# Order of the sync-engine loads (context blocks and FFN weight chunks) in the fused keys/values and ternary-weight phase

A Trainium2 kernel in raw Bass, reviewed for correctness before it was run.

## The reference

~~~python
import numpy as np
import jax
import jax.numpy as jnp
def _softmax(x, axis=-1):
    return jax.nn.softmax(x, axis=axis)
def _gelu(x):
    return jax.nn.gelu(x, approximate=True)
def _silu(x):
    return jax.nn.silu(x)
def _sigmoid(x):
    return jax.nn.sigmoid(x)
def _layernorm(x, axis=-1, eps=1e-05):
    m = jnp.mean(x, axis=axis, keepdims=True)
    v = jnp.var(x, axis=axis, keepdims=True)
    return (x - m) / jnp.sqrt(v + eps)
def _scatter_add(tgt, idx, src, axis=0):
    return tgt.at[idx].add(src)
def _segment_sum(src, seg, n):
    return jax.ops.segment_sum(src, seg, n)
kernel_name = 'mk_xattn_ffn_d2_seqx_r4_890416'
def setup_inputs(seed: int=0):
    np.random.seed(seed)
    _w = jnp.asarray
    def _rec_inputs():
        import jax
        import jax.numpy as jnp
        _rk = jax.random.key(seed)
        x = -0.0005207 + 1.001 * jax.random.normal(jax.random.fold_in(_rk, 1), (8, 256, 512), jnp.float32)
        _lenS = 256 - jax.random.randint(jax.random.fold_in(_rk, 7), (8,), 0, max(1, 256 // 4) + 1, jnp.int32)
        _lenS2 = 256 - jax.random.randint(jax.random.fold_in(_rk, 8), (8,), 0, max(1, 256 // 4) + 1, jnp.int32)
        _ctx_2048P = jax.random.normal(jax.random.fold_in(_rk, 12), (8, 16, 512), jnp.float32)
        _ctx_2048c = jax.random.dirichlet(jax.random.fold_in(_rk, 512), 0.3 * jnp.ones((16,), jnp.float32), (8, 256))
        _ctx_2048t = jnp.einsum('bsk,bkd->bsd', _ctx_2048c, _ctx_2048P)
        _ctx_2048t = _ctx_2048t * jax.lax.rsqrt(jnp.mean(jnp.square(_ctx_2048t)) + 1e-12) * 0.953939
        ctx_2048 = -5.72187e-05 + 0.999849 * (_ctx_2048t + 0.3 * jax.random.normal(jax.random.fold_in(_rk, 612), (8, 256, 512), jnp.float32))
        _validS = jnp.arange(256)[None, :] < _lenS[:, None]
        _validS2 = jnp.arange(256)[None, :] < _lenS2[:, None]
        _causal = jnp.tril(jnp.ones((256, 256), dtype=bool))
        mask_BxSx4224_bf0 = jnp.logical_not(jnp.ones((8, 256, 1056), dtype=bool))
        mask_1xSxS2_ff0 = jnp.where(jnp.ones((1, 256, 256), dtype=bool), 0.0, -1000000000.0).astype(jnp.float32)
        return (x, ctx_2048, mask_BxSx4224_bf0, mask_1xSxS2_ff0)
    x, ctx_2048, mask_BxSx4224_bf0, mask_1xSxS2_ff0 = _rec_inputs()
    def _L0_xattn_setup():
        import jax, jax.numpy as jnp
        import numpy as np
        import math
        DIM = 512
        B, Q_LEN, KV_LEN = (8, 128, 1024)
        key = jax.random.key(seed)
        ks = jax.random.split(key, 8)
        x = jax.random.normal(ks[0], (B, Q_LEN, DIM), dtype=jnp.float32)
        mask = jnp.zeros((B, Q_LEN, KV_LEN + Q_LEN), dtype=bool)
        k_cache = jax.random.normal(ks[1], (B, KV_LEN, DIM), dtype=jnp.float32)
        v_cache = jax.random.normal(ks[2], (B, KV_LEN, DIM), dtype=jnp.float32)
        scale = 1.0 / math.sqrt(DIM)
        wq = jax.random.normal(ks[3], (DIM, DIM), dtype=jnp.float32) * scale
        wk = jax.random.normal(ks[4], (DIM, DIM), dtype=jnp.float32) * scale
        wv = jax.random.normal(ks[5], (DIM, DIM), dtype=jnp.float32) * scale
        wo = jax.random.normal(ks[6], (DIM, DIM), dtype=jnp.float32) * scale
        return {'x': x, 'mask': mask, 'k_cache': k_cache, 'v_cache': v_cache, 'wq': wq, 'wk': wk, 'wv': wv, 'wo': wo}
    _L0_xattn_all = _L0_xattn_setup()
    _L0_xattn_in = {k: v for k, v in _L0_xattn_all.items() if k in ('wq', 'wk', 'wv', 'wo')}
    del _L0_xattn_all
    def _L0_ffn_setup():
        import jax, jax.numpy as jnp
        import numpy as np
        D_MODEL = 512
        HIDDEN = 4 * D_MODEL
        B, S = (2, 1024)
        def bit_linear(x, w, b):
            gamma_x = jnp.clip(jnp.max(jnp.abs(x), axis=-1, keepdims=True), 1e-05, None)
            scale_x = 127.0 / gamma_x
            x_dq = jnp.clip(jnp.round(x * scale_x), -128.0, 127.0) / scale_x
            x_ste = x + jax.lax.stop_gradient(x_dq - x)
            gamma_w = jnp.clip(jnp.mean(jnp.abs(w)), 1e-05, None)
            w_dq = jnp.clip(jnp.round(w / gamma_w), -1.0, 1.0) * gamma_w
            w_ste = w + jax.lax.stop_gradient(w_dq - w)
            return jnp.einsum('bsd,hd->bsh', x_ste, w_ste) + b
        key = jax.random.key(seed)
        ks = jax.random.split(key, 7)
        std = 0.02
        return {'x': jax.random.normal(ks[0], (B, S, D_MODEL), dtype=jnp.float32), 'gate_w': jax.random.normal(ks[1], (HIDDEN, D_MODEL), dtype=jnp.float32) * std, 'gate_b': jnp.zeros((HIDDEN,), dtype=jnp.float32), 'val_w': jax.random.normal(ks[2], (HIDDEN, D_MODEL), dtype=jnp.float32) * std, 'val_b': jnp.zeros((HIDDEN,), dtype=jnp.float32), 'out_w': jax.random.normal(ks[3], (D_MODEL, HIDDEN), dtype=jnp.float32) * std, 'out_b': jnp.zeros((D_MODEL,), dtype=jnp.float32)}
    _L0_ffn_all = _L0_ffn_setup()
    _L0_ffn_in = {k: v for k, v in _L0_ffn_all.items() if k in ('gate_w', 'gate_b', 'val_w', 'val_b', 'out_w', 'out_b')}
    del _L0_ffn_all
    def _L1_xattn_setup():
        import jax, jax.numpy as jnp
        import numpy as np
        H = 512
        NH = 16
        NKV = 4
        HD = 128
        GROUPS = NH // NKV
        EPS = 1e-06
        B, S, SE = (1, 512, 1024)
        def _rmsnorm(x, w, eps=EPS):
            xf = x.astype(jnp.float32)
            var = jnp.mean(xf * xf, axis=-1, keepdims=True)
            return (xf * jax.lax.rsqrt(var + eps)).astype(x.dtype) * w
        key = jax.random.key(seed)
        ks = jax.random.split(key, 12)
        sc = 0.02
        return {'hidden_states': jax.random.normal(ks[0], (B, S, H), jnp.float32), 'encoder_hidden_states': jax.random.normal(ks[1], (B, SE, H), jnp.float32), 'attention_mask': jnp.zeros((B, S, SE), jnp.float32), 'Wq': jax.random.normal(ks[2], (H, NH * HD), jnp.float32) * sc, 'bq': jax.random.normal(ks[3], (NH * HD,), jnp.float32) * sc, 'Wk': jax.random.normal(ks[4], (H, NKV * HD), jnp.float32) * sc, 'bk': jax.random.normal(ks[5], (NKV * HD,), jnp.float32) * sc, 'Wv': jax.random.normal(ks[6], (H, NKV * HD), jnp.float32) * sc, 'bv': jax.random.normal(ks[7], (NKV * HD,), jnp.float32) * sc, 'Wo': jax.random.normal(ks[8], (NH * HD, H), jnp.float32) * sc, 'qn_w': jnp.ones((HD,), jnp.float32), 'kn_w': jnp.ones((HD,), jnp.float32)}
    _L1_xattn_all = _L1_xattn_setup()
    _L1_xattn_in = {k: v for k, v in _L1_xattn_all.items() if k in ('Wq', 'bq', 'Wk', 'bk', 'Wv', 'bv', 'Wo', 'qn_w', 'kn_w')}
    del _L1_xattn_all
    def _L1_ffn_setup():
        import jax, jax.numpy as jnp
        import numpy as np
        B, S, H, I, E, TOP_K, NS = (2, 512, 512, 352, 8, 2, 2)
        SI = I * NS
        INIT = 0.02
        key = jax.random.key(seed)
        ks = jax.random.split(key, 9)
        f32 = jnp.float32
        return {'hidden_states': jax.random.normal(ks[0], (B, S, H), f32), 'router_w': jax.random.normal(ks[1], (E, H), f32) * INIT, 'gate_w': jax.random.normal(ks[2], (E, H, I), f32) * INIT, 'up_w': jax.random.normal(ks[3], (E, H, I), f32) * INIT, 'down_w': jax.random.normal(ks[4], (E, I, H), f32) * INIT, 's_gate_w': jax.random.normal(ks[5], (H, SI), f32) * INIT, 's_gate_b': jnp.zeros((SI,), f32), 's_up_w': jax.random.normal(ks[6], (H, SI), f32) * INIT, 's_up_b': jnp.zeros((SI,), f32), 's_down_w': jax.random.normal(ks[7], (SI, H), f32) * INIT, 's_down_b': jnp.zeros((H,), f32)}
    _L1_ffn_all = _L1_ffn_setup()
    _L1_ffn_in = {k: v for k, v in _L1_ffn_all.items() if k in ('router_w', 'gate_w', 'up_w', 'down_w', 's_gate_w', 's_gate_b', 's_up_w', 's_up_b', 's_down_w', 's_down_b')}
    del _L1_ffn_all
    return {'x': x, 'ctx_2048': ctx_2048, 'mask_BxSx4224_bf0': mask_BxSx4224_bf0, 'mask_1xSxS2_ff0': mask_1xSxS2_ff0, 'L0_xattn_wq': _L0_xattn_in['wq'], 'L0_xattn_wk': _L0_xattn_in['wk'], 'L0_xattn_wv': _L0_xattn_in['wv'], 'L0_xattn_wo': _L0_xattn_in['wo'], 'L0_ffn_gate_w': _L0_ffn_in['gate_w'], 'L0_ffn_gate_b': _L0_ffn_in['gate_b'], 'L0_ffn_val_w': _L0_ffn_in['val_w'], 'L0_ffn_val_b': _L0_ffn_in['val_b'], 'L0_ffn_out_w': _L0_ffn_in['out_w'], 'L0_ffn_out_b': _L0_ffn_in['out_b'], 'L1_xattn_Wq': _L1_xattn_in['Wq'], 'L1_xattn_bq': _L1_xattn_in['bq'], 'L1_xattn_Wk': _L1_xattn_in['Wk'], 'L1_xattn_bk': _L1_xattn_in['bk'], 'L1_xattn_Wv': _L1_xattn_in['Wv'], 'L1_xattn_bv': _L1_xattn_in['bv'], 'L1_xattn_Wo': _L1_xattn_in['Wo'], 'L1_xattn_qn_w': _L1_xattn_in['qn_w'], 'L1_xattn_kn_w': _L1_xattn_in['kn_w'], 'L1_ffn_router_w': _L1_ffn_in['router_w'], 'L1_ffn_gate_w': _L1_ffn_in['gate_w'], 'L1_ffn_up_w': _L1_ffn_in['up_w'], 'L1_ffn_down_w': _L1_ffn_in['down_w'], 'L1_ffn_s_gate_w': _L1_ffn_in['s_gate_w'], 'L1_ffn_s_gate_b': _L1_ffn_in['s_gate_b'], 'L1_ffn_s_up_w': _L1_ffn_in['s_up_w'], 'L1_ffn_s_up_b': _L1_ffn_in['s_up_b'], 'L1_ffn_s_down_w': _L1_ffn_in['s_down_w'], 'L1_ffn_s_down_b': _L1_ffn_in['s_down_b']}
def reference(x, ctx_2048, mask_BxSx4224_bf0, mask_1xSxS2_ff0, L0_xattn_wq, L0_xattn_wk, L0_xattn_wv, L0_xattn_wo, L0_ffn_gate_w, L0_ffn_gate_b, L0_ffn_val_w, L0_ffn_val_b, L0_ffn_out_w, L0_ffn_out_b, L1_xattn_Wq, L1_xattn_bq, L1_xattn_Wk, L1_xattn_bk, L1_xattn_Wv, L1_xattn_bv, L1_xattn_Wo, L1_xattn_qn_w, L1_xattn_kn_w, L1_ffn_router_w, L1_ffn_gate_w, L1_ffn_up_w, L1_ffn_down_w, L1_ffn_s_gate_w, L1_ffn_s_gate_b, L1_ffn_s_up_w, L1_ffn_s_up_b, L1_ffn_s_down_w, L1_ffn_s_down_b):
    import jax
    import jax.numpy as jnp
    def _L0_xattn_ref(x, mask, k_cache, v_cache, wq, wk, wv, wo):
        import jax, jax.numpy as jnp
        import numpy as np
        import math
        DIM = 512
        B, Q_LEN, KV_LEN = (8, 128, 1024)
        q = jnp.einsum('bsd,ed->bse', x, wq)
        k_new = jnp.einsum('bsd,ed->bse', x, wk)
        v_new = jnp.einsum('bsd,ed->bse', x, wv)
        k = jnp.concatenate([k_cache, k_new], axis=1)
        v = jnp.concatenate([v_cache, v_new], axis=1)
        scale = 1.0 / math.sqrt(q.shape[-1])
        scores = jnp.einsum('bqd,bkd->bqk', q, k) * scale
        attn = jax.nn.softmax(scores, axis=-1)
        out = jnp.einsum('bqk,bkd->bqd', attn, v)
        return jnp.einsum('bqd,ed->bqe', out, wo)
    def _L0_ffn_ref(x, gate_w, gate_b, val_w, val_b, out_w, out_b):
        import jax, jax.numpy as jnp
        import numpy as np
        D_MODEL = 512
        HIDDEN = 4 * D_MODEL
        B, S = (2, 1024)
        def bit_linear(x, w, b):
            gamma_x = jnp.clip(jnp.max(jnp.abs(x), axis=-1, keepdims=True), 1e-05, None)
            scale_x = 127.0 / gamma_x
            x_dq = jnp.clip(jnp.round(x * scale_x), -128.0, 127.0) / scale_x
            x_ste = x + jax.lax.stop_gradient(x_dq - x)
            gamma_w = jnp.clip(jnp.mean(jnp.abs(w)), 1e-05, None)
            w_dq = jnp.clip(jnp.round(w / gamma_w), -1.0, 1.0) * gamma_w
            w_ste = w + jax.lax.stop_gradient(w_dq - w)
            return jnp.einsum('bsd,hd->bsh', x_ste, w_ste) + b
        gate = jax.nn.silu(bit_linear(x, gate_w, gate_b))
        val = bit_linear(x, val_w, val_b)
        return bit_linear(gate * val, out_w, out_b)
    def _L1_xattn_ref(hidden_states, encoder_hidden_states, attention_mask, Wq, bq, Wk, bk, Wv, bv, Wo, qn_w, kn_w):
        import jax, jax.numpy as jnp
        import numpy as np
        H = 512
        NH = 16
        NKV = 4
        HD = 128
        GROUPS = NH // NKV
        EPS = 1e-06
        B, S, SE = (1, 512, 1024)
        def _rmsnorm(x, w, eps=EPS):
            xf = x.astype(jnp.float32)
            var = jnp.mean(xf * xf, axis=-1, keepdims=True)
            return (xf * jax.lax.rsqrt(var + eps)).astype(x.dtype) * w
        b, s, _ = hidden_states.shape
        se = encoder_hidden_states.shape[1]
        q = (hidden_states @ Wq + bq).reshape(b, s, NH, HD).transpose(0, 2, 1, 3)
        k = (encoder_hidden_states @ Wk + bk).reshape(b, se, NKV, HD).transpose(0, 2, 1, 3)
        v = (encoder_hidden_states @ Wv + bv).reshape(b, se, NKV, HD).transpose(0, 2, 1, 3)
        k = jnp.repeat(k, GROUPS, axis=1)
        v = jnp.repeat(v, GROUPS, axis=1)
        q = _rmsnorm(q, qn_w)
        k = _rmsnorm(k, kn_w)
        scale = 1.0 / np.sqrt(HD).astype(np.float32)
        scores = jnp.einsum('bhsd,bhed->bhse', q, k) * scale
        scores = scores + attention_mask[:, None, :, :]
        probs = jax.nn.softmax(scores.astype(jnp.float32), axis=-1).astype(q.dtype)
        out = jnp.einsum('bhse,bhed->bhsd', probs, v)
        out = out.transpose(0, 2, 1, 3).reshape(b, s, NH * HD)
        return out @ Wo
    def _L1_ffn_ref(hidden_states, router_w, gate_w, up_w, down_w, s_gate_w, s_gate_b, s_up_w, s_up_b, s_down_w, s_down_b):
        import jax, jax.numpy as jnp
        import numpy as np
        B, S, H, I, E, TOP_K, NS = (2, 512, 512, 352, 8, 2, 2)
        SI = I * NS
        INIT = 0.02
        b, s, h = hidden_states.shape
        x = hidden_states.reshape(-1, h)
        T = x.shape[0]
        num_experts = router_w.shape[0]
        logits = x @ router_w.T
        probs = jax.nn.softmax(logits.astype(jnp.float32), axis=-1)
        topk_w, topk_idx = jax.lax.top_k(probs, TOP_K)
        topk_w = topk_w / jnp.sum(topk_w, axis=-1, keepdims=True)
        combine = jnp.zeros((T, num_experts), probs.dtype)
        combine = combine.at[jnp.arange(T)[:, None], topk_idx].add(topk_w)
        def expert_step(acc, ws):
            gw, uw, dw, ce = ws
            out = jax.nn.silu(x @ gw) * (x @ uw) @ dw
            return (acc + ce[:, None].astype(out.dtype) * out, None)
        moe_out, _ = jax.lax.scan(expert_step, jnp.zeros_like(x), (gate_w, up_w, down_w, combine.T))
        shared = jax.nn.silu(x @ s_gate_w + s_gate_b) * (x @ s_up_w + s_up_b) @ s_down_w + s_down_b
        return (moe_out + shared).reshape(b, s, h)
    x = x + _L0_xattn_ref(_layernorm(x, axis=-1), mask_BxSx4224_bf0, ctx_2048, ctx_2048, L0_xattn_wq, L0_xattn_wk, L0_xattn_wv, L0_xattn_wo)
    x = x + _L0_ffn_ref(_layernorm(x, axis=-1), L0_ffn_gate_w, L0_ffn_gate_b, L0_ffn_val_w, L0_ffn_val_b, L0_ffn_out_w, L0_ffn_out_b)
    x = x + _L1_xattn_ref(_layernorm(x, axis=-1), ctx_2048, mask_1xSxS2_ff0, L1_xattn_Wq, L1_xattn_bq, L1_xattn_Wk, L1_xattn_bk, L1_xattn_Wv, L1_xattn_bv, L1_xattn_Wo, L1_xattn_qn_w, L1_xattn_kn_w)
    x = x + _L1_ffn_ref(_layernorm(x, axis=-1), L1_ffn_router_w, L1_ffn_gate_w, L1_ffn_up_w, L1_ffn_down_w, L1_ffn_s_gate_w, L1_ffn_s_gate_b, L1_ffn_s_up_w, L1_ffn_s_up_b, L1_ffn_s_down_w, L1_ffn_s_down_b)
    return x
_drawn_inputs = setup_inputs
def setup_inputs(seed=0):
    import zlib
    import numpy as np
    out = dict(_drawn_inputs(seed))
    spreads = {'L0_ffn_gate_b': (0.0, 0.8),
     'L0_ffn_val_b': (0.0, 0.659),
     'L0_ffn_out_b': (0.0, 0.1),
     'L1_xattn_qn_w': (1.0, 0.6),
     'L1_xattn_kn_w': (1.0, 0.6),
     'L1_ffn_s_gate_b': (0.0, 0.651),
     'L1_ffn_s_up_b': (0.0, 0.677),
     'L1_ffn_s_down_b': (0.0, 0.1)}
    factors = {'L1_xattn_bq': 8.0, 'L1_xattn_bk': 8.0, 'L1_xattn_bv': 3.264}
    for name, (base, spread) in spreads.items():
        noise = np.random.default_rng([zlib.crc32(name.encode()), seed]).standard_normal(out[name].shape)
        drawn = base * np.exp(spread * noise) if base else spread * noise
        out[name] = jnp.asarray(drawn.astype(out[name].dtype))
    for name, factor in factors.items():
        out[name] = (out[name] * factor).astype(out[name].dtype)
    return out
~~~

## The kernel before

This version deadlocked:

~~~text
DeadlockException: Deadlock detected!
simulate(): machine quiescent with 10 timeline(s) still parked — deadlock:
  core 0 I-1198: parked on SemWait { wait: SyncWait { sync_type: semaphore, id: 143, ant_name: Some("kv_min"), wait_mode: sem_ge_imm, wait_value: Some(8), wait_reg: None }, receive_overhead_ns: 0 }
  core 0 I-1255: parked on SemWait { wait: SyncWait { sync_type: semaphore, id: 114, ant_name: Some("kv_ctxT_hi"), wait_mode: sem_ge_imm, wait_value: Some(10), wait_reg: None }, receive_overhead_ns: 35 }
  core 0 I-1257: parked on DeviceAcquire { device: Engine { engine: Pool, component: WAIT_STAGE }, role: OTHER, parts: DeviceParts { mask: 65535, mode: 0 } }
  core 0 I-1398: parked on SemWait { wait: SyncWait { sync_type: semaphore, id: 112, ant_name: Some("kv_ctxT0_loaded"), wait_mode: sem_ge_imm, wait_value: Some(33), wait_reg: None }, receive_overhead_ns: 4 }
  core 0 I-1712: parked on SemWait { wait: SyncWait { sync_type: semaphore, id: 142, ant_name: Some("kv_scaled"), wait_mode: sem_ge_imm, wait_value: Some(8), wait_reg: None }, receive_overhead_ns: 7 }
  core 0 I-1714: parked on DeviceAcquire { device: Engine { engine: DVE, component: WAIT_STAGE }, role: OTHER, parts: DeviceParts { mask: 65535, mode: 0 } }
  core 0 I-1716: parked on DeviceAcquire { device: Engine { engine: DVE, component: WAIT_STAGE }, role: OTHER, parts: DeviceParts { mask: 65535, mode: 0 } }
[cut]
~~~

Parts that the change does not touch are left out, as marked.

~~~python
from contextlib import ExitStack
import concourse.bass as bass
from concourse import mybir
ALU = mybir.AluOpType
ACT = mybir.ActivationFunctionType
AX = mybir.AxisListType
F32 = mybir.dt.float32
F32R = mybir.dt.float32r
BF16 = mybir.dt.bfloat16
U32 = mybir.dt.uint32
P = 128
D = 512
KD = D // P
ROUND = 12582912.0
LN_EPS = 1e-5
def at(count):
    return count + 1
class Phase(ExitStack):
    def __init__(self, nc):
        super().__init__()
        self.nc, self.semaphores, self.from_zero = nc, [], []
    def semaphore(self, name):
        self.semaphores.append(self.nc.alloc_semaphore(name=name))
        return self.semaphores[-1]
    def queue_semaphore(self, name):
        self.from_zero.append(self.nc.alloc_semaphore(name=name))
# ... lines 27 to 34 left out
class Pair:
    def __init__(self, ctx, nc, name, shape):
        self.hi = ctx.enter_context(nc.sbuf_tensor(name + "_hi", shape, F32R))
        self.lo = ctx.enter_context(nc.sbuf_tensor(name + "_lo", shape, F32R))
# ... lines 39 to 58 left out
class Flow:
    def __init__(self, ctx, nc, name):
        self.mm = ctx.semaphore(name + "_product")
        self.hi = ctx.semaphore(name + "_hi_written")
        self.lo = ctx.semaphore(name + "_lo_written")
# ... lines 64 to 70 left out
def attention0(nc, banks, X, eps, ident, x_dram, ctx_dram, ctxT_dram, w_dram, B, S, ahead, wk1_dram):
    T = B * S // P
    QT = S // P
    KT = 2 * QT
    SCALE = float(D) ** -0.5
    with Phase(nc) as ctx:
        def sb(name, shape, dt=F32):
            return ctx.enter_context(nc.sbuf_tensor("a0_" + name, shape, dt))
        def sem(name):
            return ctx.semaphore("a0_" + name)
# ... lines 81 to 84 left out
        W = [pair(n, [P, KD, D]) for n in ("wq", "wk", "wv", "wo")]
# ... lines 86 to 95 left out
        V = pair("V", [P, KT, D])
# ... lines 97 to 138 left out
        def _(pool):
            def context(i):
                pool.wait_ge(s_cThi, at(i + 1))
                pool.tensor_tensor(kT.lo[:, :, 0:S], cTraw[:], f32(kT.hi[:, :, 0:S]), ALU.subtract).then_inc(s_cTlo, 1)
                pool.wait_ge(s_chi, at(i + 1))
                pool.tensor_tensor(V.lo[:, 0:QT, :], craw[:], f32(V.hi[:, 0:QT, :]), ALU.subtract).then_inc(s_clo, 1)
            context(0)
            pool.wait_ge(s_whi, at(4))
            pool.tensor_tensor(wo.lo[:], wraw[1][:], f32(wo.hi[:]), ALU.subtract).then_inc(s_wolo, 1)
            with pool.Fori(1, B) as i:
                context(i)
        @block.scalar
        def _(act):
# ... lines 152 to 275 left out
                    dve.tensor_tensor(pT.lo[:, :, dst], bank[4 + t][:].rearrange("p (k s) -> p k s", k=KT),
                                      f32(pT.hi[:, :, dst]), ALU.subtract).then_inc(pt.lo, 1)
                if more:
                    keys(i + 1)
                for m in range(2):
                    dve.wait_ge(o.hi, at(i * 2 + m + 1))
                    dve.tensor_tensor(oT.lo[:, 2 * m:2 * m + 2, :],
                                      bank[2 + m][:].rearrange("p (k s) -> p k s", k=2),
                                      f32(oT.hi[:, 2 * m:2 * m + 2, :]), ALU.subtract).then_inc(o.lo, 1)
                if next_norm:
                    norm(i + 2)
                if more:
                    values(i + 1)
                for t in range(QT):
                    dve.wait_ge(s_proj, at(i * QT + t + 1))
                    dve.wait_ge(s_rden, at(i * QT + t + 1))
                    row = X[:, bass.ds(i * QT + t, 1), :]
                    dve.scalar_tensor_tensor(row, bank[4 + t][:].rearrange("p (a n) -> p a n", a=1),
                                             rden[:, t:t + 1], row, ALU.mult, ALU.add).then_inc(s_added, 1)
            dve.wait_ge(s_x[0], at(16))
            statistics(range(QT))
            inverse(slice(0, QT), 1)
            norm(0)
            weights(0)
            transposed_x(0)
            weights(1)
            weights(2)
            dve.wait_ge(s_x[1], at(16))
            statistics(range(QT, T))
            queries(0)
            inverse(slice(QT, T), 2)
            norm(1)
            keys(0)
            values(0)
            with dve.Fori(0, B - 2) as i:
                turn(i, True, True)
            turn(B - 2, True, False)
            turn(B - 1, False, False)
        @block.tensor
        def _(pe):
            def transpose_x(i):
                for t in range(QT):
                    pe.wait_ge(s_xn, at(i * QT + t + 1))
                    pe.wait_ge(v.lo, at(i * QT))
                    for c in range(KD):
                        last = pe.transpose(bank[6 + t][:, c * P:(c + 1) * P], xn[:, t, c * P:(c + 1) * P], ident[:])
                    last.then_inc(tr.mm, 1)
            def project_T(f, w, b0):
                for m in range(2):
                    for h in range(2):
                        e = 2 * m + h
                        for c in range(KD):
                            last = matmul3(pe, bank[b0 + m][:, h * S:(h + 1) * S],
                                           part(w, slice(None), c, slice(e * P, (e + 1) * P)),
                                           part(xT, slice(None), c), c == 0, c == KD - 1)
                    last.then_inc(f.mm, 1)
            def queries(i):
                pe.wait_ge(tr.lo, at(i * QT + QT))
                project_T(q, wq, 2)
            def keys():
                project_T(k, wk, 0)
            def values():
                for t in range(QT):
                    for c in range(KD):
                        last = matmul3(pe, bank[6 + t][:], part(xT, slice(None), c, slice(t * P, (t + 1) * P)),
                                       part(wv, slice(None), c), c == 0, c == KD - 1)
                    last.then_inc(v.mm, 1)
            def turn(i, more):
                if more:
                    transpose_x(i + 1)
                pe.wait_ge(q.lo, at(i * 2 + 2))
                pe.wait_ge(k.lo, at(i * 2 + 2))
                pe.wait_ge(s_cTlo, at(i + 1))
                for t in range(QT):
                    for c in range(KD):
                        last = matmul3(pe, bank[t][:], part(qT, slice(None), c, slice(t * P, (t + 1) * P)),
                                       part(kT, slice(None), c), c == 0, c == KD - 1)
                    last.then_inc(s_scores, 1)
                if more:
                    queries(i + 1)
                pe.wait_ge(s_added, at(i * QT))
                for t in range(QT):
                    pe.wait_ge(s_exp, at(i * QT + t + 1))
                    for c in range(KT):
                        last = pe.transpose(bank[4 + t][:, c * P:(c + 1) * P], probs[:, t, c * P:(c + 1) * P],
                                            ident[:])
                    last.then_inc(pt.mm, 1)
                if more:
                    keys()
                    pe.wait_ge(q.lo, at(i * 2 + 4))
                pe.wait_ge(pt.lo, at(i * QT + QT))
                pe.wait_ge(v.lo, at(i * QT + QT))
                pe.wait_ge(s_clo, at(i + 1))
                for m in range(2):
                    for h in range(2):
                        e = 2 * m + h
                        for c in range(KT):
                            last = matmul3(pe, bank[2 + m][:, h * S:(h + 1) * S],
                                           part(V, slice(None), c, slice(e * P, (e + 1) * P)),
                                           part(pT, slice(None), c), c == 0, c == KT - 1)
                    last.then_inc(o.mm, 1)
                if more:
                    values()
                pe.wait_ge(o.lo, at(i * 2 + 2))
                for t in range(QT):
                    for c in range(KD):
                        last = matmul3(pe, bank[4 + t][:], part(oT, slice(None), c, slice(t * P, (t + 1) * P)),
                                       part(wo, slice(None), c), c == 0, c == KD - 1)
                    last.then_inc(s_proj, 1)
            transpose_x(0)
            pe.wait_ge(s_wlo, at(1))
            queries(0)
            pe.wait_ge(s_wlo, at(2))
            keys()
            pe.wait_ge(s_wlo, at(3))
            values()
            pe.wait_ge(s_wolo, at(1))
            with pe.Fori(0, B - 1) as i:
                turn(i, True)
            turn(B - 1, False)
def keys_values_ternary(nc, banks, X, eps, ones, ident, ahead, W, gamma, gb6, mv, rstd, f_dram, gb_dram, ctxT_dram, wv_dram,
                        bk_dram, bv_dram, qn_dram, kn_dram, k_dram, v_dram, B, S, G):
    T = B * S // P
    QT = S // P
    HD = P
    RMS_EPS = 1e-6
    N = len(W)
    NR = 6
    FR = W[0].shape[1] * W[0].shape[2]
    CH = 1024
    NCH = FR // CH
    with Phase(nc) as ctx:
        def sb(name, shape, dt=F32):
            return ctx.enter_context(nc.sbuf_tensor("kv_" + name, shape, dt))
        def sem(name):
            return ctx.semaphore("kv_" + name)
        wk, wv = (Pair(ctx, nc, "kv_" + n, [P, KD, D]) for n in ("wk", "wv"))
        cTraw = [ahead.ctx, sb("cTraw", [P, KD, S])]
        cT = [Pair(ctx, nc, f"kv_cT{j}", [P, KD, P]) for j in range(3)]
        kf = [sb(f"kf{j}", [P, G, HD]) for j in range(2)]
        ksq = [sb(f"ksq{j}", [P, G, HD]) for j in range(2)]
        kst = sb("kst", [P, 2, G, S])
        vst = sb("vst", [P, 2, QT, D])
        ring = [sb(f"ring{j}", [P, CH]) for j in range(NCH)]
        bk, bv = sb("bk", [P, D]), sb("bv", [P, D])
        qn, kn, wn, eps_rms, magic = (sb(n, [P, 1]) for n in ("qn", "kn", "wn", "eps_rms", "magic"))
        ksum, krms, rk = (sb(n, [P, T, G]) for n in ("ksum", "krms", "rk"))
        stats, std = sb("stats", [P, T, 6]), sb("std", [P, T])
        asum, asums, rgamma = sb("asum", [P, N, NCH]), sb("asums", [P, N]), sb("rgamma", [P, N])
        grow = vst[0:NR, :, :, :].rearrange("p a t n -> p (a t n)")
        grest = kst[0:NR, :, :, :].rearrange("p a g s -> p (a g s)")
        kb, ktb, vb, tot = banks[0:2], banks[2:4], banks[4:6], banks[6]
        s_const, s_small, s_grow, s_gpart = sem("constants"), sem("small_loaded"), sem("gate_rows_loaded"), sem("gate_parts")
        s_wv, s_whi, s_wlo, s_wn = sem("wv_loaded"), sem("w_hi"), sem("w_lo"), sem("norm_weight")
        s_c = [sem(f"ctxT{j}_loaded") for j in range(2)]
        s_chi, s_clo = sem("ctxT_hi"), sem("ctxT_lo")
        s_k, s_kf, s_ksq, s_ksum, s_krms, s_rk, s_kn, s_kt, s_kev = (sem(n) for n in (
            "k_product", "k_biased", "k_squared", "k_summed", "k_rms", "k_rrms", "k_normed", "k_transposed", "k_staged"))
        s_v, s_vf = sem("v_product"), sem("v_staged")
        s_st = [ctx.queue_semaphore(f"kv_kv{j}_stored") for j in range(2)]
        s_ring = [sem(f"ring{j}_loaded") for j in range(NCH)]
        s_abs, s_asum, s_tot, s_g, s_rg = (sem(n) for n in ("abs_sum", "abs_summed", "total", "gamma", "rgamma"))
        s_sc, s_min, s_done = sem("scaled"), sem("min"), sem("ternary")
        s_stats, s_mv, s_std, s_rstd = sem("stats"), sem("mean_var"), sem("std"), sem("rstd")
        ctx.start()
        block = ctx.enter_context(nc.Block())
        flat = [w[:].rearrange("p k n -> p (k n)") for w in W]
        half = lambda first: range(first, first + NCH // 2)
        measured = {0: (0, range(0, 3)), 1: (0, range(3, 6)), 2: (0, range(6, 8)), 6: (1, half(0)), 7: (1, half(4)),
                    11: (2, half(0)), 12: (2, half(4))}
        averaged = {3: 0, 8: 1, 13: 2}
        rounded = {4: (0, half(0)), 5: (0, half(4)), 9: (1, half(0)), 10: (1, half(4)), 14: (2, half(0)), 15: (2, half(4))}
        @block.sync
        def _(sp):
            def context(b):
                j = b % 2
                if b >= 2:
                    sp.wait_ge(s_chi, at(2 * b - 2))
                    sp.wait_ge(s_clo, at(2 * b - 2))
                sp.dma_start(cTraw[j][:], ctxT_dram[:, :, b * S:(b + 1) * S]).then_inc(s_c[j], 16)
            def chunk(w, c):
                if w:
                    sp.wait_ge(s_min, at((w - 1) * NCH + c + 1))
                k, n = f_dram[w].shape[1], f_dram[w].shape[2]
                if n > CH:
                    src = f_dram[w][:, c * CH // n:c * CH // n + 1, c * CH % n:c * CH % n + CH]
                else:
                    src = f_dram[w][:, c * CH // n:(c + 1) * CH // n, :]
                sp.dma_start(ring[c][:].rearrange("p (k n) -> p k n", n=min(n, CH)), src).then_inc(s_ring[c], 16)
            sp.dma_start(grow, gb_dram.partition_broadcast(NR)).then_inc(s_grow, 16)
            sp.dma_start(bk[:], bk_dram.partition_broadcast(P)).then_inc(s_small, 16)
            sp.dma_start(qn[:], qn_dram).then_inc(s_small, 16)
            sp.dma_start(kn[:], kn_dram).then_inc(s_small, 16)
            sp.dma_start(bv[:], bv_dram.partition_broadcast(P)).then_inc(s_small, 16)
            chunk(0, 0)
            sp.wait_ge(s_wlo, at(1))
            sp.dma_start(ahead.raw[:], wv_dram).then_inc(s_wv, 16)
            context(1)
            for c in range(1, NCH):
                chunk(0, c)
            context(2)
            context(3)
            for c in range(NCH):
                chunk(1, c)
            context(4)
            context(5)
            for c in range(NCH):
                chunk(2, c)
            context(6)
            context(7)
        @block.gpsimd
        def _(pool):
            def context_lo(t):
                pool.wait_ge(s_chi, at(t + 1))
                src = cTraw[t // QT % 2][:, :, t % QT * P:(t % QT + 1) * P]
                pool.tensor_tensor(cT[t % 3].lo[:], src, f32(cT[t % 3].hi[:]), ALU.subtract).then_inc(s_clo, 1)
            def store(b):
                j = b % 2
                pool.wait_ge(s_vf, at((b + 1) * QT))
                pool.dma_start(v_dram[:, b * QT:(b + 1) * QT, :], vst[:, j, :, :]).then_inc(s_st[j], 16)
                pool.wait_ge(s_kev, at((b + 1) * QT))
                pool.dma_start(k_dram[:, :, b * S:(b + 1) * S], kst[:, j, :, :]).then_inc(s_st[j], 16)
            pool.memset(eps_rms[:], RMS_EPS).then_inc(s_const, 1)
            pool.memset(magic[:], ROUND).then_inc(s_const, 1)
            pool.memset(gb6[:], 0.0).then_inc(s_const, 1)
            for t in range(3):
                context_lo(t)
            for t in range(T):
                if t + 3 < T:
                    context_lo(t + 3)
                if t >= 3 and t % 2:
                    store((t - 3) // 2)
            store(B - 1)
            for j in range(2):
                pool.wait_ge(s_st[j], B // 2 * 32)
        @block.scalar
        def _(act):
            def context_hi(t):
                b = t // QT
                if b == 0:
                    act.wait_ge(ahead.ctx_loaded, 16)
                else:
                    act.wait_ge(s_c[b % 2], at((b // 2 + b % 2) * 16))
                if t >= 3:
                    act.wait_ge(s_v, at(t - 2))
                src = cTraw[b % 2][:, :, t % QT * P:(t % QT + 1) * P]
                act.activation(cT[t % 3].hi[:], src, ACT.Copy).then_inc(s_chi, 1)
            def squares(t):
                act.wait_ge(s_kf, at(t + 1))
                act.wait_ge(s_ksum, at(max(t - 1, 0)))
                act.activation(ksq[t % 2][:], kf[t % 2][:], ACT.Square).then_inc(s_ksq, 1)
            def root(t):
                act.wait_ge(s_ksum, at(t + 1))
                act.activation(krms[:, t, :], ksum[:, t, :], ACT.Sqrt, bias=eps_rms[:], scale=1.0 / HD).then_inc(s_krms, 1)
            def keys_out(t):
                b = t // QT
                act.wait_ge(s_kt, at(t + 1))
                if b >= 2:
                    act.wait_ge(s_st[b % 2], b // 2 * 32)
                act.activation(kst[:, b % 2, :, t % QT * P:(t % QT + 1) * P],
                               ktb[t % 2][:].rearrange("p (g s) -> p g s", g=G), ACT.Copy, scale=wn[:]).then_inc(s_kev, 1)
            def absolute(w, c):
                act.wait_ge(s_ring[c], at(w * 16 + 16))
                act.activation(flat[w][:, c * CH:(c + 1) * CH], ring[c][:], ACT.Abs, accum_out=asum[:, w, c:c + 1]).then_inc(s_abs, 1)
            def scaled(w, c):
                act.wait_ge(s_rg, at(w + 1))
                act.activation(ring[c][:], ring[c][:], ACT.Identity, bias=magic[:], scale=rgamma[:, w:w + 1]).then_inc(s_sc, 1)
            act.wait_ge(ahead.raw_loaded, 16)
            act.activation(wk.hi[:], ahead.raw[:], ACT.Copy).then_inc(s_whi, 1)
            context_hi(0)
            context_hi(1)
            act.wait_ge(s_const, at(3))
            act.wait_ge(s_wv, at(16))
            act.activation(wv.hi[:], ahead.raw[:], ACT.Copy).then_inc(s_whi, 1)
            context_hi(2)
            for t in range(T + 1):
                w, cs = measured.get(t, rounded.get(t, (0, range(0))))
                piece = absolute if t in measured else scaled
                if t < T:
                    squares(t)
                for c in cs[0:1]:
                    piece(w, c)
                if t < T:
                    root(t)
                if t >= 1:
                    keys_out(t - 1)
                for c in cs[1:2]:
                    piece(w, c)
                if t + 3 < T:
                    context_hi(t + 3)
                for c in cs[2:]:
                    piece(w, c)
                if t == T - 1:
                    act.wait_ge(s_mv, at(T))
                    act.activation(std[:], mv[:, :, 1], ACT.Sqrt, bias=eps[:]).then_inc(s_std, 1)
        @block.vector
        def _(dve):
            def biased(t):
                dve.wait_ge(s_k, at(t + 1))
                dve.wait_ge(s_kt, at(max(t - 1, 0)))
                dve.wait_ge(s_ksq, at(max(t - 1, 0)))
                dve.tensor_tensor(kf[t % 2][:].rearrange("p g n -> p (g n)"), kb[t % 2][:], bk[:], ALU.add).then_inc(s_kf, 1)
            def summed(t):
                dve.wait_ge(s_ksq, at(t + 1))
                dve.tensor_reduce(ksum[:, t, :], ksq[t % 2][:], AX.X, ALU.add).then_inc(s_ksum, 1)
            def normed(t):
                dve.wait_ge(s_krms, at(t + 1))
                dve.reciprocal(rk[:, t, :], krms[:, t, :]).then_inc(s_rk, 1)
                dve.wait_ge(s_rk, at(t + 1))
                dve.tensor_tensor(kf[t % 2][:], kf[t % 2][:], rk[:, t, :].unsqueeze(2).broadcast_to([P, G, HD]),
                                  ALU.mult).then_inc(s_kn, 1)
            def values_out(t):
                b = t // QT
                dve.wait_ge(s_v, at(t + 1))
                if b >= 2:
                    dve.wait_ge(s_st[b % 2], b // 2 * 32)
                dve.tensor_tensor(vst[:, b % 2, t % QT, :], vb[t % 2][:], bv[:], ALU.add).then_inc(s_vf, 1)
            def scale_of(w):
                dve.wait_ge(s_abs, at((w + 1) * NCH))
                dve.tensor_reduce(asums[:, w:w + 1], asum[:, w, :], AX.X, ALU.add).then_inc(s_asum, 1)
            def inverse_of(w):
                dve.wait_ge(s_tot, at(w + 1))
                dve.tensor_scalar(gamma[:, w:w + 1], tot[:, w:w + 1], 1.0 / (P * FR), 1e-5, ALU.mult,
                                  ALU.max).then_inc(s_g, 1)
                dve.wait_ge(s_g, at(w + 1))
                dve.reciprocal(rgamma[:, w:w + 1], gamma[:, w:w + 1]).then_inc(s_rg, 1)
            def ternary(w, c):
                n = w * NCH + c
                out = flat[w][:, c * CH:(c + 1) * CH]
                dve.wait_ge(s_sc, at(n + 1))
                dve.tensor_scalar(out, ring[c][:], ROUND, 1.0, ALU.subtract, ALU.min).then_inc(s_min, 1)
                dve.wait_ge(s_min, at(n + 1))
                dve.tensor_scalar(out, out, -1.0, None, ALU.max).then_inc(s_done, 1)
            def statistics(t):
                dve.bn_stats(stats[:, t, :], X[:, t, :]).then_inc(s_stats, 1)
                dve.wait_ge(s_stats, at(t + 1))
                dve.bn_aggr(mv[:, t, :], stats[:, t, :]).then_inc(s_mv, 1)
            dve.wait_ge(s_whi, at(1))
            dve.tensor_tensor(wk.lo[:], ahead.raw[:], f32(wk.hi[:]), ALU.subtract).then_inc(s_wlo, 1)
            dve.wait_ge(s_small, at(64))
            dve.tensor_tensor(wn[:], qn[:], kn[:], ALU.mult).then_inc(s_wn, 1)
            dve.wait_ge(s_grow, at(16))
            dve.wait_ge(s_const, at(3))
            dve.tensor_copy(gb6[0:NR, :], grow).then_inc(s_gpart, 1)
            dve.wait_ge(s_whi, at(2))
            dve.tensor_tensor(wv.lo[:], ahead.raw[:], f32(wv.hi[:]), ALU.subtract).then_inc(s_wlo, 1)
            dve.wait_ge(s_gpart, at(1))
            dve.tensor_tensor(grest, grow, gb6[0:NR, :], ALU.subtract).then_inc(s_gpart, 1)
            dve.wait_ge(s_gpart, at(2))
            dve.tensor_copy(gb6[0:3, :], grest[0:3, :]).then_inc(s_gpart, 1)
            dve.wait_ge(s_gpart, at(3))
            dve.tensor_tensor(gb6[0:1, :], grest[0:1, :], gb6[0:1, :], ALU.subtract).then_inc(s_gpart, 1)
            for t in range(T + 1):
                w, cs = rounded.get(t, (0, range(0)))
                if t < T:
                    biased(t)
                if t == 0:
                    dve.wait_ge(s_gpart, at(4))
                if t >= 1:
                    values_out(t - 1)
                if t < T:
                    summed(t)
                    if t in averaged:
                        scale_of(averaged[t])
                    for c in cs[0:1]:
                        ternary(w, c)
                    normed(t)
                    statistics(t)
                    for c in cs[1:]:
                        ternary(w, c)
                    if t in averaged:
                        inverse_of(averaged[t])
            dve.wait_ge(s_std, at(1))
            dve.reciprocal(rstd[:], std[:]).then_inc(s_rstd, 1)
        @block.tensor
        def _(pe):
            def keys(t):
                pe.wait_ge(s_clo, at(t + 1))
                pe.wait_ge(s_kf, at(max(t - 1, 0)))
                for k in range(KD):
                    last = matmul3(pe, kb[t % 2][:], part(cT[t % 3], slice(None), k), part(wk, slice(None), k), k == 0,
                                   k == KD - 1)
                last.then_inc(s_k, 1)
            def transposed(t):
                pe.wait_ge(s_kn, at(t + 1))
                pe.wait_ge(s_kev, at(max(t - 1, 0)))
                for g in range(G):
                    last = pe.transpose(ktb[t % 2][:, g * P:(g + 1) * P], kf[t % 2][:, g, :], ident[:])
                last.then_inc(s_kt, 1)
            def values(t):
                pe.wait_ge(s_vf, at(max(t - 1, 0)))
                for k in range(KD):
                    last = matmul3(pe, vb[t % 2][:], part(cT[t % 3], slice(None), k), part(wv, slice(None), k), k == 0,
                                   k == KD - 1)
                last.then_inc(s_v, 1)
            pe.wait_ge(s_wlo, at(1))
            for t in range(T):
                keys(t)
                if t >= 1:
                    transposed(t - 1)
                if t == 0:
                    pe.wait_ge(s_wlo, at(2))
                values(t)
                if t in averaged:
                    w = averaged[t]
                    pe.wait_ge(s_asum, at(w + 1))
                    pe.wait_ge(s_g, at(w))
                    pe.matmul(tot[:, w:w + 1], ones[:], asums[:, w:w + 1], start=True, stop=True).then_inc(s_tot, 1)
            transposed(T - 1)
def ffn0(nc, banks, X, eps, ident, W, gamma, gb6, mv, rstd, b_dram, x1T_dram, ahead, first, wq_dram, mask_dram, bq_dram,
         k_dram, v_dram, T):
    H = W[0].shape[2]
    NH = H // 512
    KH = H // P
    GROUPS = [(0, 1), (1, 4)] + [(t, t + 4) for t in range(4, T, 4)]
    GT = 4
    XS = 2 * GT
    HALF = H // 2
    NR = 6
    C = first.K.hi.shape[1]
    wg, wv, wo = W
    group = lambda t: next(g for g, (a, b) in enumerate(GROUPS) if a <= t < b)
    with Phase(nc) as ctx:
        def sb(name, shape, dt=F32):
            return ctx.enter_context(nc.sbuf_tensor("f0_" + name, shape, dt))
        def sem(name):
            return ctx.semaphore("f0_" + name)
# ... lines 703 to 1055 left out
def attention1(nc, banks, X, ident, ones, ahead, first, wq1, x1T_dram, wq_dram, wo_dram, k_dram, v_dram, B, S, G):
    QT = S // P
    NB = 2
    C = NB * S
    NC = B // NB
    HG = 4
    CT = C // P
    U = NC * HG
    HD = P
    RMS_EPS = 1e-6
    with Phase(nc) as ctx:
        def sb(name, shape, dt=F32):
            return ctx.enter_context(nc.sbuf_tensor("a1_" + name, shape, dt))
        def sem(name):
            return ctx.semaphore("a1_" + name)
# ... lines 1071 to 1077 left out
        K = [first.K, pair("K", [P, C])]
        V = [first.V, pair("V", [P, CT, HD])]
# ... lines 1080 to 1088 left out
        s_wload = ctx.queue_semaphore("a1_w_loaded")
        s_wqhi, s_wqlo, s_wohi, s_wolo = sem("wq_hi"), sem("wq_lo"), sem("wo_hi"), sem("wo_lo")
        s_kraw, s_vraw = (ctx.queue_semaphore(f"a1_{n}_loaded") for n in "KV")
        s_khi, s_klo, s_vhi, s_vlo = (sem(n) for n in ("k_hi", "k_lo", "v_hi", "v_lo"))
        s_xc = [ctx.queue_semaphore(f"a1_x{j}_loaded") for j in range(2)]
# ... lines 1094 to 1385 left out
def router_shared(nc, banks, X, eps, ident, ones, weight, slot, tile_expert, token, rw_dram, sdb_dram, gw_dram, uw_dram,
                  dw_dram, gb_dram, ub_dram, xn_dram, table_dram, E0, T, E, I, NT, TT):
    TOP = 2
    C = 512
    NC = T * P // C
    CT = C // P
    MT = [(m, min(P, I - m)) for m in range(0, I, P)]
    M = len(MT)
    full, tail = I // P, MT[-1][1]
    with Phase(nc) as ctx:
        def sb(name, shape, dt=F32):
            return ctx.enter_context(nc.sbuf_tensor("r_" + name, shape, dt))
        def sem(name):
            return ctx.semaphore("r_" + name)
# ... lines 1400 to 1451 left out
        s_zero, s_scat, s_tok = (ctx.queue_semaphore("r_" + n) for n in ("table_zeroed", "scattered", "tokens_loaded"))
        ctx.start()
        block = ctx.enter_context(nc.Block())
        chunk = lambda c: range(c * CT, (c + 1) * CT)
        @block.sync
        def _(sp):
# ... lines 1458 to 1505 left out
        def _(act):
            def transposed(c):
                for t in chunk(c):
                    act.wait_ge(tr.mm, at(t + 1))
                    act.activation(xT.hi[:, :, t * P:(t + 1) * P], tb[t % 2][:].rearrange("p (k s) -> p k s", k=KD),
# ... lines 1511 to 1548 left out
        def _(dve):
            def norm(c):
                for t in chunk(c):
                    if c:
                        dve.wait_ge(tr.mm, at(t - CT + 1))
# ... lines 1554 to 1556 left out
            def transposed(c):
                for t in chunk(c):
                    dve.wait_ge(tr.hi, at(t + 1))
                    cols = slice(t * P, (t + 1) * P)
# ... lines 1561 to 1686 left out
            positions()
            for t in chunk(1):
                add(t)
            hidden(2, 0)
            experts_of_tiles()
            hidden(2, 1)
            hidden(2, 2)
            for t in chunk(2):
                add(t)
            for m in range(M):
                hidden(3, m)
            for t in chunk(3):
                add(t)
        @block.tensor
        def _(pe):
# ... lines 1702 to 1723 left out
            def transposed(c):
                for t in chunk(c):
                    transpose(t)
            def hidden(c, m):
# ... lines 1728 to 1781 left out
def routed_experts(nc, banks, ident, tile_expert, token, gw_dram, uw_dram, dw_dram, xn_dram, y_dram, E, I, NT, TT):
    CT = TT // P
    MT = [(m, min(P, I - m)) for m in range(0, I, P)]
    M = len(MT)
    full, tail = I // P, MT[-1][1]
    with Phase(nc) as ctx:
        def sb(name, shape, dt=F32):
            return ctx.enter_context(nc.sbuf_tensor("m_" + name, shape, dt))
        def sem(name):
            return ctx.semaphore("m_" + name)
# ... lines 1792 to 1804 left out
        s_x = [ctx.queue_semaphore(f"m_x{j}_gathered") for j in range(2)]
# ... lines 1806 to 1811 left out
        NP = NT // 2
# ... lines 1813 to 2006 left out
def shared_experts(nc, banks, X, ident, weight, slot, gw_dram, uw_dram, dw_dram, gb_dram, ub_dram, xn_dram, y_dram,
                   out_dram, E0, T, E, I):
    TOP = 2
    C = 512
    NC = T * P // C
    CT = C // P
    MT = [(m, min(P, I - m)) for m in range(0, I, P)]
    M = len(MT)
    with Phase(nc) as ctx:
        def sb(name, shape, dt=F32):
            return ctx.enter_context(nc.sbuf_tensor("e_" + name, shape, dt))
        def sem(name):
            return ctx.semaphore("e_" + name)
# ... lines 2020 to 2035 left out
        s_yg = [[ctx.queue_semaphore(f"e_y{j}{n}_gathered") for n in range(TOP)] for j in range(2)]
# ... lines 2037 to 2042 left out
        UNITS = E * NC
        ring = lambda t: slice(t % (2 * CT) * P, (t % (2 * CT) + 1) * P)
        PER = T // UNITS
# ... lines 2046 to 2207 left out
def program(nc, a, out, stop=4):
    B, S, _ = a["x"].shape
    T = B * S // P
    with ExitStack() as ctx:
        X = ctx.enter_context(nc.sbuf_tensor("X", [P, T, D], F32))
        eps = ctx.enter_context(nc.sbuf_tensor("eps", [P, 1], F32))
        ident = ctx.enter_context(nc.sbuf_tensor("ident", [P, P], F32))
        ones = ctx.enter_context(nc.sbuf_tensor("ones", [P, P], F32))
        banks = [ctx.enter_context(nc.psum_tensor(f"bank{j}", [P, 512], F32)) for j in range(8)]
        s_const = ctx.enter_context(nc.semaphore("constants"))
        s_out = ctx.enter_context(nc.semaphore("stored"))
# ... lines 2219 to 2229 left out
        G, HG, C = 4, 4, 512
        k_dram = nc.dram_tensor("K", (P, G, B * S), F32, kind="Internal").ap()
        v_dram = nc.dram_tensor("V", (P, T, D), F32, kind="Internal").ap()
        x1T_dram = [nc.dram_tensor(f"x1T_{n}", (P, KD, B * S), F32, kind="Internal").ap() for n in ("hi", "lo")]
        with Phase(nc) as cx:
            sb = lambda name, shape, dt=F32: cx.enter_context(nc.sbuf_tensor(name, shape, dt))
            ahead = Ahead(sb("ahead_raw", [P, KD, D]), sb("ahead_ctx", [P, KD, S]),
                          cx.queue_semaphore("ahead_raw_loaded"), cx.queue_semaphore("ahead_ctx_loaded"))
            attention0(nc, banks, X, eps, ident, tok(a["x"]), tok(a["ctx"]), ktile(a["ctxT"]),
                       [ktile(a[n]) for n in ("wqT", "wkT", "wvT", "woT")], B, S, ahead, ktile(a["Wk"]))
            H = a["gwT"].shape[1]
# ... lines 2241 to 2244 left out
            W = [place("f_wg", [P, KD, H], BF16, 0), place("f_wv", [P, KD, H], BF16, size // 3),
# ... lines 2246 to 2262 left out
        if stop >= 4:
            E = a["rwT"].shape[1]
            EA, _, I = a["egw"].shape
            TT = 2 * P
            NT = 2 * B * S // TT + E
            dram = lambda name, shape, dt: nc.dram_tensor(name, shape, dt, kind="Internal").ap()
# ... lines 2269 to 2271 left out
            with ExitStack() as cx:
                sb = lambda name, shape, dt: cx.enter_context(nc.sbuf_tensor(name, shape, dt))
# ... lines 2274 to 2289 left out
def _layout(inputs):
# ... lines 2291 to 2293 left out
    E, _, I = g("L1_ffn_gate_w").shape
# ... lines 2295 to 2316 left out
def kernel(**inputs):
# ... lines 2318 to 2322 left out
    for name, a in _layout(inputs).items():
        a = np.ascontiguousarray(a)
        arrays["in_" + name] = a
        args[name] = nc.dram_tensor("in_" + name, a.shape, mybir.dt.from_np(a.dtype), kind="ExternalInput").ap()
    out = nc.dram_tensor("out", (8, 256, 512), F32, kind="ExternalOutput").ap()
# ... lines 2328 to 2331 left out
~~~

## The change

The phase projects keys and values for sixteen context tiles. Meanwhile it streams three FFN weight matrices through an eight-slot ring to measure their mean magnitude, scale them and round them to ternary. One sync queue feeds both streams. The change reorders that queue so that each context block is requested before the weight chunks whose slots free up only after the block has been used. Blocks 2 to 4 now come ahead of matrix 1, block 5 sits between its two halves, and blocks 6 and 7 come ahead of matrix 2.

~~~diff
--- before.py
+++ after.py
@@ -472,18 +472,19 @@
             sp.dma_start(ahead.raw[:], wv_dram).then_inc(s_wv, 16)
             context(1)
             for c in range(1, NCH):
                 chunk(0, c)
-            context(2)
-            context(3)
-            for c in range(NCH):
+            for b in (2, 3, 4):
+                context(b)
+            for c in half(0):
                 chunk(1, c)
-            context(4)
             context(5)
+            for c in half(4):
+                chunk(1, c)
+            for b in (6, 7):
+                context(b)
             for c in range(NCH):
                 chunk(2, c)
-            context(6)
-            context(7)
         @block.gpsimd
         def _(pool):
             def context_lo(t):
                 pool.wait_ge(s_chi, at(t + 1))
~~~

## The check

The check is the build for the chip, then a run in the instruction-level simulator with its race detector on. The run must end, and the outputs must be finite and agree with the reference within bounds. The ways it can end:

A. it passes
B. a data race: two accesses to the same memory (SBUF, PSUM or DRAM) that nothing orders, a PSUM bank conflict among them
C. a semaphore race: a wait that different increments can meet, or an increment or clear that is not ordered with a wait and can change what the wait sees
D. deadlock or hang: instructions wait on each other for ever, whether the build finds the cycle, the simulator stops, or the run times out
E. NaN or inf turns up in an output or on the way
F. wrong values: finite, but they differ from the reference by more than the check allows
G. a read of memory that was never written or still holds another tile's data, or an access out of bounds
H. the build refuses the kernel: no space, an operand or instruction that the hardware rules do not allow, or a check of the builder such as low-precision accumulation
I. the chip stops the program with an error

## The review, before the run

Constants: T=16, QT=2, NCH=8, N=3. Plain semaphores start at one, so `at(n)` means n increments. The old dump shows `kv_ctxT0_loaded` waited for 33, which agrees.

**The old cycle.** SP stood at `chunk(1, 6)`, needing seven `s_min`. DVE stood at `ternary(0, 6)`, needing seven `s_sc`. ACT at t=5 stood in `context_hi(8)`, ahead of `scaled(0, 6)`, needing block 4. SP issued block 4 only after `chunk(1, 7)`. The new order issues `context(4)` before any `chunk(1, c)`, which cuts this cycle.

**Deadlock under the new order, SP line by line.**
- `context(2)`, `context(3)`, `context(4)` need 2, 4 and 6 of `s_chi` and `s_clo`. ACT makes `context_hi(5)` at t=2, and Pool's `context_lo(5)` comes before its first store. ACT first needs block 4 at t=5.
- `chunk(1, 0..3)` need `s_min` 1 to 4, from DVE t=4. ACT needs them at t=6.
- `context(5)` needs 8 tiles. `context_hi(7)` runs at ACT t=4 and block 5 is needed by `context_hi(10)` at t=7.
- `chunk(1, 4..7)` need `s_min` 5 to 8, from DVE t=5. `scaled(0, 6)` now follows a `context_hi(8)` that can complete. ACT needs these chunks at t=7.
- `context(6)` needs 10 tiles (ACT t=6) and is used at t=9. `context(7)` needs 12 (ACT t=8) and is used at t=11.
- `chunk(2, 0..3)` need `s_min` 9 to 12 (DVE t=9) and are used at ACT t=11. `chunk(2, 4..7)` need 13 to 16 (DVE t=10) and are used at t=12.

Every one of these waits is released in an earlier trip than the first use of its own load and of every load behind it, so SP closes no cycle. Pool's `store(b)` needs `keys_out(2b+1)` and `values_out(2b+1)`, both from trip 2b+2. The next `context_lo(2b+7)` is not needed before trip 2b+7. The matmul into `tot` at t=3, 8, 13 needs 8, 16, 24 `s_abs`, complete by ACT t=2, 7, 12.

**Buffers reused in flight.**
- `cTraw[j]`: `context(b)` waits for 2b-2 of both `s_chi` and `s_clo`. This covers both readers of block b-2, ACT and Pool. Safe.
- `ring[c]`: `sp.wait_ge(s_min, at((w - 1) * NCH + c + 1))` follows the DVE read, which follows ACT's in-place scaling through `s_sc`. Safe.
- `cT[t % 3]`: `context_hi(t)` waits for `values(t-3)`. Safe.
- `vst`, `kst`: writers wait on `s_st` at 32 per pair of stores. The final wait of 128 equals four blocks of two DMAs of 16. Safe.
- `grow` and `grest` alias `vst` and `kst`. The `s_gpart` wait at t=0 precedes `values_out(0)` and, through `normed(0)`, `keys_out(0)`. Safe.

**Semaphore counts.** `s_c[0]` gets 16, 32, 48 from blocks 2, 4, 6, and `s_c[1]` gets 16 to 64 from blocks 1, 3, 5, 7. Waits use `(b // 2 + b % 2) * 16`, which matches. The Trainium skill's page "DMA: Bandwidth & Descriptors" warns that two in-flight DMAs sharing a semaphore can meet each other's wait. Here `context(b+2)` cannot start before ACT has consumed block b, so increments do not mix. `s_ring[c]` has the same protection through `s_min`.

**PSUM.** `kb`, `vb`, `ktb` alternate by t%2, guarded by `s_kf`, `s_vf`, `s_kev`. `tot` has its own bank, ordered by `s_g`. Unchanged.

**Shapes and names.** `half` is defined before the sync block. `half(0)` and `half(4)` cover chunks 0 to 7 exactly once, and contexts 1 to 7 each appear once. Sources are [P,1,1024] for the first two matrices and [P,2,512] for the third, matching the ring view.

**Numerics.** The data paths are untouched. Rounding by 1.5·2^23 and then clipping gives exact bf16 ternaries.

**Least trust.** The old run stopped with ACT and DVE at t=5 of this phase, so these were not exercised in that run: their trips 6 to 16, `ffn0`, `attention1` and the expert phases. Those phases are mostly not shown. The residual risk lies there rather than in the reordering.

Chances: A 0.70, B 0.06, C 0.03, D 0.08, E 0.02, F 0.07, G 0.02, H 0.01, I 0.01.
Forecast: A.

## The result

The version passed the check. It also gave the right result on a Trainium2 chip.

## Why

The earlier dump and this pass differ by the sync queue alone, so the queue order decides.

**The cycle that was there.** In the old sync stream all eight `chunk(1, c)` stood ahead of `context(4)`. In ACT's trip 5, `context_hi(8)` stands after `cs[1:2]` and ahead of `scaled(0, 6)`. In DVE's trip 5, `ternary(0, 6)` comes under `for c in cs[1:]:`.

The dump fits these places, with `at(n)` as n + 1. `kv_min` at 8 is `chunk(1, 6)`, and `kv_scaled` at 8 is `ternary(0, 6)`. `kv_ctxT0_loaded` at 33 is `context_hi(8)`, and `kv_ctxT_hi` at 10 is Pool's `context_lo(8)`. So SP at `chunk(1, 6)` waited for DVE's `ternary(0, 6)`, which waited for ACT's `scaled(0, 6)`. ACT stood before that, in `context_hi(8)`, waiting for the block-4 load that SP held behind `chunk(1, 6)`.

**Why it is gone.** `for b in (2, 3, 4):` now stands ahead of the first `chunk(1, c)`. Block 4 waits for six tiles, which ACT finishes in trip 2 and Pool in its own trip 2, before Pool's first store. Neither needs anything later in the sync queue. ACT then reaches `scaled(0, 6)` and `scaled(0, 7)`.

**A second cycle, by count (not run).** The old order also put all `chunk(2, c)` ahead of `context(6)`. In trip 9 ACT does `scaled(1, 0)`, `scaled(1, 1)`, `context_hi(12)`, then `scaled(1, 2)`. `context_hi(12)` needs block 6. SP would have stood at `chunk(2, 2)`, needing `ternary(1, 2)` and so `scaled(1, 2)`, with block 6 behind it. Moving block 4 alone would have deadlocked again, four trips later. `for b in (6, 7):` ahead of matrix 2 removes this too. Blocks 5 and 7 are first needed in trips 7 and 11, after the chunks that stood ahead of them could be issued. By the same count their moves were not needed to end the deadlock.

**The slip on the other side (not run).** A context load placed too early also closes a cycle. `context(6)` needs ten tiles, and the tenth is `context_hi(9)` in ACT's trip 6, after `absolute(1, 0)` and `absolute(1, 1)`. Ahead of `chunk(1, 0)` it would wait for ACT while ACT waits for `chunk(1, 0)`. In the new order it follows all of matrix 1.

**Reuse of `cTraw`.** Moving a load earlier cannot overwrite live data, because `context` carries its own guards: `sp.wait_ge(s_chi, at(2 * b - 2))` and the same on `s_clo`. Before block 4 these count tiles 0 to 5, so both readers of block 2 are done. Without the `s_clo` wait, Pool could still be reading `src` when the next block lands.

**Load counts.** `s_c[0]` reaches 16, 32, 48 and `s_c[1]` reaches 16 to 64, as `at((b // 2 + b % 2) * 16)` expects. Block b + 2 is issued only after ACT has waited for block b, so two loads never fill one wait between them.

**Reuse of `ring`.** `sp.wait_ge(s_min, at((w - 1) * NCH + c + 1))` follows DVE's last read of the slot. The order of chunks among themselves did not change, and `half(0)` with `half(4)` issues each once.

**Not settled.** No run separates the moves from one another. The left-out phases passed in the same run, but their ordering cannot be argued from the lines printed.

## On a chip

A simulator pass shows one set of DMA latencies; the page "DMA: Bandwidth & Descriptors" of the Trainium skill says that only the full semaphore increment means all data has landed, and the context and ring waits here count full multiples of 16. The right result on a Trainium2 chip supports this for that run, and nothing shown tells how many times it was repeated.

## The review in hindsight

The forecast was right. The deciding step was to place each wait in its engine's stream: "ACT at t=5 stood in `context_hi(8)`, ahead of `scaled(0, 6)`, needing block 4", then "The new order issues `context(4)` before any `chunk(1, c)`". All four semaphore waits in the printed part of the dump agree with that reading. The walk down the new sync queue, with the trip that releases each wait and the trip that needs each load from block 4 on, closed the other half of the question.

One real gap: the review names the old order's fault as a single cycle, "The old cycle". The old code held a second one by count, between `chunk(2, 2)` and `context_hi(12)` in trip 9. The review's figures for `context(6)`, "(ACT t=6) and is used at t=9", clear the new order. They do not say that the old place of that load would have stopped the kernel as well, and so do not explain why moving block 4 alone would not do.

## What to carry to other kernels

When one in-order queue feeds two streams, list for each request the trip, and the place within the trip, that releases its wait and that first needs its data (here both fell in trip 5), and check that no request stands behind one released only after that need. Do this to the end of the loop: a deadlock dump shows where the run stopped and not a cycle that would come later, and the same pattern may return for the next matrix or block. When requests are moved earlier, check also that the reuse waits travel with them and that the new place does not wait for an engine that needs a request further back.
